# A change to a kernel

A Trainium2 kernel in raw Bass. Each change is traced through the code before it is run; then its result is given, and at the end why.

## The kernel

This version passes the check below. Parts that the changes do not touch are left out, as marked.

~~~python
import itertools
from contextlib import ExitStack
import concourse.bass as bass
from concourse import mybir
F32 = mybir.dt.float32
BF16 = mybir.dt.bfloat16
FP8 = mybir.dt.float8e4
FP16 = mybir.dt.float16
U8 = mybir.dt.uint8
I32 = mybir.dt.int32
ALU = mybir.AluOpType
ACT = mybir.ActivationFunctionType
# ... lines 13 to 15 left out
def bass_gnn_resnorm(nc, x, src, dst, edge_attr, W, b, out):
    N, D = x.shape
    E, ED = edge_attr.shape
    P = 128
    TILES = 8
    GROUP = TILES * P
    GROUPS = -(-E // GROUP)
# ... lines 23 to 32 left out
    EXTRA = ED + 1
    PARTS = 3
    PART_AT = (0, EXTRA, EXTRA + ED)
    WIDE = EXTRA + 2 * ED
    ROW = PARTS * D
    EPS = 1e-5
    DENSE = 20
    SCATTERED = (DENSE * BATCH * E // N - GROUP) // (2 * GROUP) * 2
    LOOSE = GROUPS - SCATTERED
    BLOCKS = -(-N // P)
    CHUNKS = 7
    CHUNK = BLOCKS // CHUNKS
# ... lines 45 to 47 left out
    assert FULL == GROUPS - 1 and TAIL * TILES + FULL * GROUP == E and BATCHES % 2 == 0
    assert BLOCKS == CHUNK * CHUNKS and BLOCKS * P == BATCHES * BATCH and BATCHES == 4 * CHUNKS
# ... lines 50 to 55 left out
    UPPER = -(-DENSE * BATCH // 512)
    assert LINE % STRIDE == 0
# ... lines 58 to 64 left out
    BUILT = DENSE * CHUNKS
    assert CHUNKS * WIDTH == BATCH and COLUMNS <= 512
    POSITIONS = DENSE * CHUNKS
    def need_abs(batch):
        return min(GROUPS, -(-((batch + 1) * BATCH * E // N) // GROUP) + 2)
    def groups_needed(batch):
        return 0 if batch < DENSE - 1 else need_abs(batch) - SCATTERED
    LATE = ((DENSE - 1) // 4, CHUNKS - 1)
    EARLY = tuple(c for c in range(CHUNKS) if c not in LATE)
# ... lines 74 to 76 left out
    first_plan, later_plan = Plan(), Plan()
    LAG = 10
    first_plan.span = POSITIONS + LAG
    later_plan.span = POSITIONS
    first_plan.chunk_at = [None] * LAG + [(d, c) for d in range(DENSE) for c in range(CHUNKS)]
    later_plan.chunk_at = ([(0, c) for c in EARLY] + [(1, c) for c in EARLY] + [(0, c) for c in LATE]
                           + [(1, c) for c in LATE] + [(d, c) for d in range(2, DENSE) for c in range(CHUNKS)])
    first_plan.group_at = [4 + i * (first_plan.span - 18) // (LOOSE - 1) for i in range(LOOSE)]
    later_plan.group_at = [10 + i * (POSITIONS - 13) // (LOOSE - 1) for i in range(LOOSE)]
    for plan in (first_plan, later_plan):
        plan.group_of = {q: i for i, q in enumerate(plan.group_at)}
        assert len(plan.group_of) == LOOSE
        plan.opens = {d: min(q for q, at in enumerate(plan.chunk_at) if at and at[0] == d) for d in range(DENSE)}
        plan.closes = {d: max(q for q, at in enumerate(plan.chunk_at) if at and at[0] == d) for d in range(DENSE)}
        plan.number = [sum(1 for at in plan.chunk_at[:q] if at) for q in range(plan.span)]
    UNITS = []
    for t in range(first_plan.span):
        if t < SCATTERED:
            UNITS.append((t, t, None))
        if t in first_plan.group_of:
            UNITS.append((t, SCATTERED + first_plan.group_of[t], first_plan.group_of[t]))
    assert sorted(g for _, g, _ in UNITS) == list(range(GROUPS))
    UNIT_OF_GROUP = {g: u for u, (_, g, _) in enumerate(UNITS)}
    EDGE_UNIT_AT = {t: u for u, (t, _, i) in enumerate(UNITS) if i is None}
    LOOSE_UNIT_AT = {t: u for u, (t, _, i) in enumerate(UNITS) if i is not None}
    ADDS_AFTER = list(itertools.accumulate(1 if i is None else 3 for _, _, i in UNITS))
    def units_needed(batch):
        return [UNIT_OF_GROUP[g] for g in range(SCATTERED if batch >= DENSE else 0, need_abs(batch))]
    def first_adds(batch):
        return ADDS_AFTER[max(units_needed(batch))]
    first_plan.start, later_plan.start = {}, {}
    ready = {}
    for batch in range(BATCHES):
        sums = max(UNITS[u][0] for u in units_needed(batch)) + 1
        ready[batch] = max(sums, first_plan.closes[batch] + 1) if batch < DENSE else sums
    at = 0
    for batch in sorted(range(BATCHES), key=lambda batch: ready[batch]):
        at = max(ready[batch], at + 4)
        first_plan.start[batch] = at
    for batch in range(BATCHES):
        later_plan.start[batch] = later_plan.closes[batch] + 1 if batch < DENSE else 0
        if groups_needed(batch):
            later_plan.start[batch] = max(later_plan.start[batch],
                                          later_plan.group_at[groups_needed(batch) - 1] + 1)
    for plan in (first_plan, later_plan):
        plan.order = sorted(range(BATCHES), key=lambda batch: plan.start[batch])
    PLANS = [first_plan] + [later_plan] * (LAYERS - 1)
    def trail(layer):
        return max(PLANS[layer].start.values()) + STORE_STEP[layer] + 3 - PLANS[layer].span
    PAIRS = []
    TURN_AT = {CHUNKS * d - 3: d for d in range(1, DENSE)}
    PAIRS.append(("keys", 0))
    for t in range(BUILT):
        if t in TURN_AT:
            PAIRS.append(("keys", TURN_AT[t]))
        PAIRS.extend(("bins", t * PER_WINDOW // 2 + i) for i in range(PER_WINDOW // 2))
    PAIR_OF = {use: u for u, use in enumerate(PAIRS)}
    with ExitStack() as ctx:
# ... lines 135 to 140 left out
        table_x = nc.dram_tensor("table_x", (BATCHES * BATCH, ROW), BF16).ap()
        table_a = nc.dram_tensor("table_a", (BATCHES * BATCH, ROW), BF16).ap()
        table_b = nc.dram_tensor("table_b", (BATCHES * BATCH, ROW), BF16).ap()
        matrix = nc.dram_tensor("matrix", (DENSE * P, CHUNKS * PIECE), U8).ap()
# ... lines 145 to 149 left out
        tables = [table_x, table_a, table_b, table_a, table_b]
# ... lines 151 to 159 left out
        index_all = sb("index_all", [P, LOOSE, TILES], I32)
        cut_index = sb("cut_index", [BINS, DENSE], I32)
        row_parts = sb("row_parts", [P, 2, TILES, ROW], BF16)
        edge_in = sb("edge_in", [P, 2, TILES * ED])
        edge_held = sb("edge_held", [P, 2, TILES * WIDE + D - WIDE])
        edge_f = edge_held[:, :, 0:TILES * WIDE].rearrange("p k (j c) -> p k j c", c=WIDE)
# ... lines 166 to 181 left out
        assert CHUNK * D == 2 * BATCH
# ... lines 183 to 191 left out
        edge_high = edge_bits[:, :, 0:TILES * WIDE].rearrange("p k (j c) -> p k j c", c=WIDE)
# ... lines 193 to 198 left out
        x_i, lane_i, bin_i = (of.bitcast(I32) for of in (x_i, lane_i, bin_i))
        lane_f, x_f = (lane_f0, lane_f1), (x_f0, x_f1)
        key_tile = build[0:BINS, ring_words + 8 * BINS:ring_words + 8 * BINS + P]
        assert ring_words + 8 * BINS + P <= 6 * BATCH
# ... lines 203 to 206 left out
        by_group, at = of_words(sums_own, 0, pairs, 2 * GROUP)
        by_group_f, at = of_words(sums_own, at, pairs, 2 * GROUP)
        hot_low, at = of_words(sums_own, 0, P, hot_words)
        at = max(at, 4 * GROUP)
        dst_i, at = of_words(sums_own, at, P, GROUPS * TILES)
        dst_f, at = of_words(sums_own, at, P, GROUPS * TILES)
        line_f, at = of_words(sums_own, at, P, LINE + HALO)
        key_f, at = of_words(sums_own, at, P, LINE + NEAR_HALO)
        step_f, at = of_words(sums_own, at, P, LINE + HALO)
        hot_high, at = of_words(sums_own, at, P, SAMPLES * UPPER // 2 + 1)
        low_f, at = of_words(sums_own, at, P, SAMPLES)
        high_f, at = of_words(sums_own, at, P, SAMPLES)
        high_i, at = of_words(sums_own, at, P, SAMPLES)
        hist, at = of_words(sums_own, at, P, UPPER)
        prefix_a, at = of_words(sums_own, at, P, UPPER)
        prefix_b, at = of_words(sums_own, at, P, UPPER)
        cuts, at = of_words(sums_own, at, P, UPPER)
        cuts_i, at = of_words(sums_own, at, P, UPPER)
        verdict, at = of_words(sums_own, at, P, 12)
        bounds, at = of_words(sums_own, at, pairs, 6)
        below, at = of_words(sums_own, at, P, P)
        ones, at = of_words(sums_own, at, P, P)
        pad, at = of_words(sums_own, at, 1, P)
        assert at <= NODES
        by_group, dst_i, cuts_i, high_i = (of.bitcast(I32) for of in (by_group, dst_i, cuts_i, high_i))
# ... lines 232 to 235 left out
        line_dst, at = of_words(spare, 0, P, LINE + HALO)
        line_src, at = of_words(spare, at, P, LINE + NEAR_HALO)
        bin_line, at = of_words(spare, at, P, LINE + NEAR_HALO)
        lane_line, at = of_words(spare, at, P, LINE + NEAR_HALO)
        near_32, at = of_words(spare, at, P, GROUPS * TILES)
        least_all, at = of_words(spare, at, P, GROUPS)
        assert at <= SLOTS * PIECE // 4
        line_dst, line_src, bin_line, lane_line = (of.bitcast(I32) for of in (line_dst, line_src, bin_line, lane_line))
        near_32 = near_32.rearrange("p (g j) -> p g j", j=TILES)
        count_far, at = of_words(spare, 0, P, WINDOW)
        far, at = of_words(spare, at, P, 2 * TILES)
        far = far.rearrange("p (k j) -> p k j", k=2)
        wide_row, at = of_words(spare, at, 1, GROUPS)
        wide_row = wide_row.bitcast(I32)
        index, at = of_words(spare, at, P, 2 * TILES)
        index = index.bitcast(I32).rearrange("p (k j) -> p k j", k=2)
        assert at <= LINE + HALO
# ... lines 253 to 262 left out
        names = ("dst_in group_in line_in weights_in const const_i cleared prep least_out least_in "
                 "near_ready onehot_ready summed added group_done edge_spread edge_rest edge_split "
# ... lines 265 to 272 left out
        S = {n: sem(n) for n in names}
        landed = [sem(f"landed{k}") for k in range(2)]
# ... lines 275 to 278 left out
        parts_landed = [sem(f"parts_landed{c}") for c in range(CHUNKS)]
        x_landed = [sem(f"x_landed{k}") for k in range(4)]
        stored = [sem(f"stored{k}") for k in range(2)]
        def before(layer, layers=range(LAYERS)):
# ... lines 283 to 316 left out
        def nodes_of(batch):
            return bass.ds(batch * BATCH, BATCH)
        def whole_phase(stages):
            def step_of(m):
                for step in sorted(stages):
# ... lines 322 to 347 left out
        def x_loads(c):
            return 16 * (c // 4 + 1 + (1 if c == CHUNKS - 1 and N % P else 0))
# ... lines 350 to 353 left out
        def _(sp):
# ... lines 355 to 371 left out
            sp.dma_start(index_all[:, 0:LOOSE - 1, :],
                         src[edges:full].rearrange("(g p j) -> p g j", p=P, j=TILES)).then_inc(S["index_in"], 16)
            sp.dma_start(index_all[0:tail, LOOSE - 1, :],
# ... lines 375 to 384 left out
            for layer in range(LAYERS):
                for half in range(2):
                    c = slice(half * D, (half + 1) * D)
                    if layer < GCN1:
                        loads = [(weights[0:D, layer, c], W[layer][D:2 * D, :]),
                                 (weights[D:2 * D, layer, c], W[layer][0:D, :]),
                                 (edge_w[ED:EXTRA, layer, c], b[layer].rearrange("(o d) -> o d", o=1))]
                        for part in range(PARTS):
                            loads.append((edge_w[PART_AT[part]:PART_AT[part] + ED, layer, c],
                                          W[layer][2 * D:2 * D + ED, :]))
# ... lines 395 to 398 left out
                    for to, of in loads:
                        sp.dma_start(to, of).then_inc(S["weights_in"], 16)
                        n += 1
            assert n == WEIGHT_LOADS
# ... lines 403 to 408 left out
            sp.dma_start(cut_index[:, :], cut_dram[0:DENSE * BINS].rearrange("(d p) -> p d", p=BINS),
# ... lines 410 to 414 left out
            def attributes(u, g, k):
                held = TAIL if isinstance(g, int) and g == FULL else P
                reach_alone(sp, S["edge_spread"], u - 1)
                sp.dma_start(edge_in[0:held, k, :],
                             edge_attr[bass.ds(g * GROUP, held * TILES), :].rearrange("(p j) d -> p (j d)", j=TILES)
# ... lines 420 to 423 left out
            def sources(layer, g, k):
                held = TAIL if isinstance(g, int) and g == FULL else P
                gathers = layer * HALF_GROUPS + (g // 2 if isinstance(g, int) else (g - k) // 2)
                reach_alone(sp, landed[k], gathers * TILES * 16)
                of = src[bass.ds(g * GROUP, held * TILES)]
                sp.dma_start(index[0:held, k, :], of.rearrange("(p j) -> p j", j=TILES)).then_inc(fetched[k], 16)
            def store_of(layer):
                def store(n, k, nodes, last):
                    reach_alone(sp, S["rows_ready"], before(layer) + n + 1)
                    if layer < LAYERS - 1:
                        sp.dma_start(tables[layer + 1][nodes, :].rearrange("(q p) d -> p q d", p=TURN),
# ... lines 435 to 446 left out
            def counts_load(j):
# ... lines 448 to 452 left out
                if layer == 0:
                    for k in range(2):
                        sp.wait_ge(window_stored[k], 16 * len(range(k, (batch + 1) * CHUNKS, 2)))
# ... lines 456 to 458 left out
                rows = matrix[batch * P:(batch + 1) * P, :].rearrange("l (v s) -> l v s", v=CHUNKS)
                sp.dma_start(counts[:, slot, :].bitcast(U8).rearrange("p (v s) -> p v s", v=CHUNKS),
                             rows[:, :, c * CHUNK * WIDTH:(c + 1) * CHUNK * WIDTH]).then_inc(counts_landed[slot], 16)
            def window_store(w):
                batch, v = divmod(w, CHUNKS)
# ... lines 464 to 466 left out
            def parts_load(layer, c):
                for k, value in enumerate(stores_of(layer - 1, batches_of(c))):
                    reach(sp, stored[k], value)
                sp.dma_start(parts[:, c * CHUNK:(c + 1) * CHUNK, :], table_chunk(tables[layer], c)
# ... lines 471 to 476 left out
            def first_attributes(t):
                for of, at in ((LOOSE_UNIT_AT, t + 1), (EDGE_UNIT_AT, t + 2)):
                    if at in of:
                        u = of[at]
# ... lines 481 to 488 left out
                    for g in range(2):
                        sources(layer, g, g)
                    rounds(sp, lambda pair: [sources(layer, pair * 2 + k, k) for k in range(2)], 1, GROUPS // 2 - 1)
                    for g in range(GROUPS - 2, GROUPS):
                        sources(layer, g, g % 2)
                    def stores(m):
                        for k in range(2):
                            store_of(layer)(m * 2 + k, k, nodes_of(m * 2 + k),
                                            isinstance(m, int) and m * 2 + k == BATCHES - 1)
                    rounds(sp, stores, 0, HALF - 1)
                    stores(HALF - 1)
            with sp.If(is_uneven < 1):
                issued = 0
                for t in (-2, -1):
                    first_attributes(t)
                for layer in range(LAYERS):
                    plan = PLANS[layer]
                    for q in range(plan.span):
                        if layer and q < trail(layer - 1):
                            stores_at(layer - 1, PLANS[layer - 1].span + q)
                        stores_at(layer, q)
                        if layer == 0:
                            first_attributes(q)
                            if q < BUILT:
                                window_store(q)
                        at = q + (2 if layer == 0 else SLOTS)
                        until = layer * POSITIONS + (plan.number[at] + 1 if at < plan.span else
                                                     POSITIONS + at - plan.span + 1)
                        if layer == 0 and at < LAG:
                            until = 0
                        while issued < min(until, LAYERS * POSITIONS):
                            counts_load(issued)
                            issued += 1
                        c = q - (plan.span - CHUNKS)
                        if layer < LAYERS - 1 and c in EARLY:
                            sp.wait_ge(S["counts_used"], layer * POSITIONS + plan.number[q] + 1)
                            parts_load(layer + 1, c)
                for q in range(trail(LAYERS - 1)):
                    stores_at(LAYERS - 1, POSITIONS + q)
            sp.wait_ge(stored[0], 16 * LAYERS * HALF)
            sp.wait_ge(stored[1], 16 * LAYERS * HALF)
            sp.wait_ge(S["tail_stored"], 16)
        @block.gpsimd
        def _(pool):
            pool.iota(count_i[:, 0:P], pattern=[[1, P]], base=0, channel_multiplier=0).then_inc(S["const_i"], 1)
            pool.wait_ge(S["const"], 2)
            pool.iota(count_i[:, 0:P], pattern=[[1, P]], base=0, channel_multiplier=-1).then_inc(S["const_i"], 1)
            pool.wait_ge(S["const"], 4)
            pool.iota(count_i[0:WIDE, 0:P], pattern=[[0, P]], base=0, channel_multiplier=1).then_inc(S["const_i"], 1)
            pool.wait_ge(S["const"], 6)
            pool.iota(count_i[:, 0:COLUMNS], pattern=[[1, COLUMNS]], base=0, channel_multiplier=0).then_inc(S["const_i"], 1)
            def gather(layer, k, of_tile):
                for j in range(TILES):
                    pool.indirect_dma_start(
                        out=row_parts[:, k, j, :], out_offset=None, in_=tables[layer],
                        in_offset=bass.IndirectOffsetOnAxis(ap=of_tile(j), axis=0),
                    ).then_inc(landed[k], 16)
            def gather_keys(d):
                reach(pool, S["key_turned"], d)
                pool.indirect_dma_start(
                    out=key_tile[:, :], out_offset=None, in_=key_rows,
                    in_offset=bass.IndirectOffsetOnAxis(ap=cut_index[:, d:d + 1], axis=0),
                ).then_inc(S["key_landed"], 16)
            def gather_uneven(layer):
                def gather_group(g, k):
                    gathers = layer * HALF_GROUPS + (g // 2 if isinstance(g, int) else (g - k) // 2)
                    reach_alone(pool, fetched[k], gathers * 16 + 16)
                    reach_alone(pool, S["group_done"], UNEVEN.first(layer) + g - 1)
                    gather(layer, k, lambda j: index[:, k, j:j + 1])
                return gather_group
            pool.wait_ge(S["uneven_ready"], 1)
            pool.wait_ge(S["cuts_in"], 16)
            pool.wait_ge(S["index_in"], 32)
            is_uneven = pool.value_load(uneven[0:1, 0:1], min_val=0, max_val=1)
            with pool.If(is_uneven > 0):
                pool.wait_ge(S["x_stored"], 16 * CHUNKS)
                for layer in range(LAYERS):
                    for k in range(2):
                        reach(pool, stored[k], 16 * layer * HALF)
# ... lines 568 to 583 stand in the diff
                    for i in range(LOOSE):
                        pool.wait_ge(S["summed"], EVEN.first(layer) + i - 1)
                        gather(layer, i % 2, lambda j: index_all[:, i, j:j + 1])
        @block.scalar
        def _(act):
            def spread_edges(spent):
                def spread(u, k):
                    landings = u // 2 if isinstance(u, int) else (u - k) // 2
                    reach(act, edge_landed[k], landings * 16 + 16)
                    reach(act, spent, u - 1)
                    act.copy(edge_f[:, k, :, 0:ED], edge_in[:, k, :].rearrange("p (j d) -> p j d", d=ED)
                             ).then_inc(S["edge_spread"], 1)
                return spread
            def stages(way, layer):
                bank = [way.bank(layer, k) for k in range(2)]
                base = before(layer)
                ln = before(layer, (LN1, LN2))
                sq = before(layer, (LN1, GCN1, LN2))
                def hold_degree(n, k, nodes):
                    reach(act, S["deg_ready"], base + n + 1)
                    reach(act, S["own_ready"], base + n - 1)
                    act.copy(d_stage[:, k, :], side[bank[k]][:, 0:BATCH]).then_inc(S["deg_held"], 1)
                def degree_root(n, k, nodes):
                    reach(act, S["result_ready"], base + n - 1)
                    reach(act, S["deg_ready"], base + n + 1)
                    act.activation(d_stage[:, k, :], side[bank[k]][:, 0:BATCH], ACT.Sqrt,
                                   bias=shift[:, 0:1]).then_inc(S["deg_held"], 1)
                def clear_sums(n, k, nodes):
                    reach_alone(act, S["conv_ready"], base + n + 1)
                    act.copy(sums_own[0:D, nodes], zeros[0:D, :].to_broadcast((D, BATCH))
                             ).then_inc(S["cleared_sums"], 1)
                def relu_and_clear(n, k, nodes):
                    reach(act, S["conv_ready"], base + n + 1)
                    reach(act, S["turned_ready"], base + n - 1)
                    act.activation(h_stage[:, k, :], conv[bank[k]][0:D, 0:BATCH], ACT.Relu).then_inc(S["result_ready"], 1)
                    clear_sums(n, k, nodes)
                def hold_relu_and_clear(n, k, nodes):
                    hold_degree(n, k, nodes)
                    relu_and_clear(n, k, nodes)
                def root_and_clear(n, k, nodes):
                    degree_root(n, k, nodes)
                    clear_sums(n, k, nodes)
                def square(n, k, nodes):
                    reach(act, S["centered"], ln + n + 1)
                    reach(act, S["rstd_ready"], ln + n - 1)
                    act.activation(q_stage[D:2 * D, k, :], conv[bank[k]][0:D, 0:BATCH],
                                   ACT.Square).then_inc(S["squared"], 1)
                def square_and_root(n, k, nodes):
                    square(n, k, nodes)
                    degree_root(n, k, nodes)
                def deviation(n, k, nodes):
                    reach(act, S["variance"], ln + n + 1)
                    act.activation(q_stage[:, k, :], side[bank[k]][:, 0:BATCH], ACT.Sqrt,
                                   bias=shift[:, 1:2]).then_inc(S["var_root"], 1)
                def gcn_relu(n, k, nodes):
                    reach(act, S["scaled"], sq + n + 1)
                    reach(act, S["result_ready"], base + n - 1)
                    reach(act, S["own_ready"], base + n - 1)
                    act.activation(q_stage[:, k, :], r_stage[:, k, :], ACT.Relu,
                                   bias=bias[:, 0:1]).then_inc(S["squared"], 1)
                def part_high(n, k, nodes):
                    reach(act, S["turned_ready"], base + n + 1)
                    reach_alone(act, stored[k], 16 * layer * HALF + (n // 2 if isinstance(n, int) else (n - k) // 2) * 16)
                    act.copy(turned_parts[:, k, :, 0:D],
                             side[bank[k]][0:TURN, 0:TURNS * D].rearrange("p (q d) -> p q d", d=D)
                             ).then_inc(S["part_high"], 1)
                def part_mid(n, k, nodes):
                    reach(act, S["part_rest"], base + n + 1)
                    act.copy(turned_parts[:, k, :, D:2 * D], turned[:, k, :, :]).then_inc(S["part_mid"], 1)
                def rows(n, k, nodes):
                    reach(act, S["turned_ready"], base + n + 1)
                    reach_alone(act, stored[k], 16 * layer * HALF + (n // 2 if isinstance(n, int) else (n - k) // 2) * 16)
                    act.copy(turned[:, k, :, :].rearrange("p q d -> p (q d)"),
                             side[bank[k]][0:TURN, 0:TURNS * D]).then_inc(S["rows_ready"], 1)
                return {0: {1: hold_degree, 2: relu_and_clear, 3: part_high, 4: part_mid},
                        1: {1: hold_relu_and_clear, 2: part_high, 3: part_mid},
                        LN1: {1: clear_sums, 2: square_and_root, 3: deviation, 5: part_high, 6: part_mid},
                        GCN1: {1: root_and_clear, 2: gcn_relu, 3: part_high, 4: part_mid},
                        LN2: {1: degree_root, 3: square, 4: deviation, 6: rows}}[layer]
# ... lines 663 to 675 left out
            for c in range(CHUNKS):
# ... lines 677 to 688 left out
                if c + 4 < CHUNKS:
# ... lines 690 to 703 left out
            with act.If(is_uneven < 1):
                spread = spread_edges(S["summed"])
# ... lines 706 to 715 left out
                def late_parts(layer, c):
# ... lines 717 to 719 left out
                    act.dma_start(parts[:, c * CHUNK:(c + 1) * CHUNK, :], table_chunk(tables[layer], c)
                                  ).then_inc(parts_landed[c], 16)
                spread(0, 0)
                for t in range(first_plan.span):
                    steps_at(stages(EVEN, 0), first_plan, t)
# ... lines 725 to 727 left out
                    if t in LOOSE_UNIT_AT:
                        spread(LOOSE_UNIT_AT[t], LOOSE_UNIT_AT[t] % 2)
# ... lines 730 to 732 left out
                    if t + 1 in EDGE_UNIT_AT:
                        spread(EDGE_UNIT_AT[t + 1], EDGE_UNIT_AT[t + 1] % 2)
# ... lines 735 to 737 left out
                for layer in range(1, LAYERS):
                    last = PLANS[layer - 1]
                    for q in range(POSITIONS):
                        if q < trail(layer - 1):
                            steps_at(stages(EVEN, layer - 1), last, last.span + q)
                            for c in LATE:
                                finished = max(last.start[n] for n in batches_of(c)) + STORE_STEP[layer - 1] + 1
                                if q == max(finished - last.span, 0):
# ... lines 746 to 750 left out
        def _(dve):
# ... lines 752 to 754 left out
            dve.memset(index_all[:, LOOSE - 1, :], 0).then_inc(S["cleared"], 1)
# ... lines 756 to 769 left out
            dve.tensor_scalar(deg_row[:, :], count_i[0:WIDE, 0:P], float(ED), None, ALU.is_equal).then_inc(S["const"], 1)
# ... lines 771 to 776 left out
            dve.memset(edge_f[:, :, :, ED:EXTRA], 1.0).then_inc(S["const"], 1)
# ... lines 778 to 789 left out
            dve.tensor_tensor(bounds[:, 2:4], bounds[:, 2:4], bounds[:, 0:2], ALU.subtract).then_inc(S["prep"], 1)
# ... lines 791 to 826 left out
            of, to = prefix_a, prefix_b
            shift_by = 1
            while shift_by < UPPER:
                then(dve.tensor_copy(to[:, 0:shift_by], of[:, 0:shift_by]))
                then(dve.tensor_tensor(to[:, shift_by:UPPER], of[:, shift_by:UPPER], of[:, 0:UPPER - shift_by], ALU.add))
                of, to = to, of
                shift_by *= 2
            then(dve.tensor_tensor(cuts, pair_bank[1][:, 1, 0:UPPER], of, ALU.add))
# ... lines 835 to 839 left out
            then(dve.tensor_tensor(to[:, 0:UPPER - 1], cuts[:, 1:UPPER], cuts[:, 0:UPPER - 1], ALU.subtract))
            then(dve.tensor_reduce(verdict[:, 0:1], to[:, 0:UPPER - 1], AX.X, ALU.min))
            then(dve.tensor_reduce(verdict[:, 1:2], hist, AX.X, ALU.max))
            then(dve.tensor_tensor(step_f[:, own], line_f[:, one], line_f[:, own], ALU.subtract))
            then(dve.tensor_reduce(verdict[:, 2:3], step_f[:, own], AX.X, ALU.min))
            then(dve.tensor_tensor(step_f[:, own], line_f[:, off], line_f[:, own], ALU.subtract))
# ... lines 846 to 856 left out
            then(dve.tensor_scalar(verdict[:, 4:5], verdict[:, 4:5], float(DENSE * BATCH), None, ALU.is_ge))
# ... lines 858 to 864 left out
            dve.tensor_tensor(near_32, dst_f.rearrange("p (g j) -> p g j", j=TILES),
                              least_all.unsqueeze(2).to_broadcast((P, GROUPS, TILES)),
                              ALU.subtract).then_inc(S["near_ready"], 1)
# ... lines 868 to 873 left out
            for (first, nodes), (last, _) in zip(floors, floors[1:] + [(GROUPS, 0)]):
# ... lines 875 to 882 left out
            for c in range(CHUNKS):
# ... lines 884 to 886 left out
                dve.tensor_tensor(table_in[c % 4], table_in[c % 4], parts[:, blocks, 0:D],
                                  ALU.subtract).then_inc(S["x_rest"], 1)
                dve.wait_ge(S["x_mid"], c + 1)
                dve.tensor_tensor(parts[:, blocks, 2 * D:3 * D], table_in[c % 4], parts[:, blocks, D:2 * D],
                                  ALU.subtract).then_inc(S["x_low"], 1)
# ... lines 892 to 898 left out
            def of_group(targets, g):
                return targets[:, bass.ds(g, 1), :].rearrange("p o j -> p (o j)")
# ... lines 901 to 904 left out
            def add_edges(bank, at, done, column=0):
                to = edge_resid[0:WIDE, bass.ds(at, WINDOW)]
                dve.tensor_tensor(to, bank[0:WIDE, column:column + WINDOW], to, ALU.add).then_inc(done, 1)
            def add_rows(bank, at, done, count_before):
                to = sums_own[0:D, bass.ds(at, WINDOW)]
# ... lines 910 to 912 left out
            def group_place(g):
                return dve.value_load(least_row[0:1, bass.ds(g, 1)], min_val=0, max_val=N - 1)
            def add(way, layer, g, k):
                held = g if layer is None else way.adds(layer) + g * 2
                reach(dve, S["summed"], (0 if layer is None else way.first(layer)) + g + 1)
# ... lines 918 to 923 left out
            def add_unit(u):
                held = ADDS_AFTER[u - 1] if u else 0
                dve.wait_ge(S["summed"], u + 1)
# ... lines 927 to 933 left out
            def add_far(layer, g):
# ... lines 935 to 937 left out
                wide = dve.value_load(wide_row[0:1, bass.ds(g, 1)], min_val=0, max_val=1)
                with dve.If(wide > 0):
                    reach(dve, S["added"], held)
                    dve.tensor_scalar(far[:, 0, :], of_group(near_32, g), least_all[:, bass.ds(g, 1)], 1.0,
# ... lines 942 to 969 left out
            def split_edges(u, k):
                high, mid, low = (edge_f[:, k, :, at:at + ED] for at in PART_AT)
                reach(dve, S["edge_spread"], u + 1)
                dve.tensor_tensor(mid, high, edge_high[:, k, :, 0:ED], ALU.subtract).then_inc(S["edge_rest"], 1)
                reach(dve, S["edge_rest"], u + 1)
                dve.tensor_tensor(low, mid, edge_high[:, k, :, PART_AT[1]:PART_AT[1] + ED], ALU.subtract
                                  ).then_inc(S["edge_split"], 1)
            def uneven_edges(g, k):
# ... lines 978 to 981 left out
                split_edges(g, k)
# ... lines 983 to 994 left out
            def stages(way, layer):
# ... lines 996 to 1054 left out
                    inverse_root(n, k, nodes)
                    reach(dve, S["conv_ready"], base + n + 1)
                    reach(dve, S["dinv_ready"], sq + n + 1)
                    reach(dve, S["centered"], ln + n - 1)
                    dve.tensor_tensor(d_stage[:, k, :], conv[bank[k]][:, 0:BATCH], dinv[:, k, :],
                                      ALU.mult).then_inc(S["scaled_first"], 1)
                    reach(dve, S["scaled_first"], n + 1)
                    dve.scalar_tensor_tensor(out=r_stage[D:2 * D, k, :], in0=d_stage[D:2 * D, k, :],
                                             scalar=bias[D:2 * D, 1:2], in1=edge_resid[D:2 * D, nodes],
                                             op0=ALU.add, op1=ALU.add).then_inc(S["scaled"], 1)
                def last_result(n, k, nodes):
                    norm(n, k)
                    reach(dve, S["turned_ready"], base + n - 1)
                    dve.tensor_tensor(h_stage[:, k, :], conv[bank[k]][0:D, 0:BATCH], d_stage[0:D, k, :],
                                      ALU.mult).then_inc(S["result_ready"], 1)
                def part_rest(n, k, nodes):
                    reach(dve, S["part_high"], base + n + 1)
                    dve.tensor_tensor(turned[:, k, :, :],
                                      side[bank[k]][0:TURN, 0:TURNS * D].rearrange("p (q d) -> p q d", d=D),
                                      turned_parts[:, k, :, 0:D], ALU.subtract).then_inc(S["part_rest"], 1)
                def part_low(n, k, nodes):
                    reach(dve, S["part_mid"], base + n + 1)
                    dve.tensor_tensor(turned_parts[:, k, :, 2 * D:3 * D], turned[:, k, :, :],
                                      turned_parts[:, k, :, D:2 * D], ALU.subtract).then_inc(S["rows_ready"], 1)
                return {0: {1: own_term, 2: own_next, 3: part_rest, 4: part_low},
                        1: {1: own_next, 2: part_rest, 3: part_low},
                        LN1: {1: residual, 2: inverse_root, 3: normalize, 5: part_rest, 6: part_low},
                        GCN1: {1: scale, 2: gcn_result, 3: part_rest, 4: part_low},
                        LN2: {1: scale_and_residual, 4: last_result}}[layer]
            dve.wait_ge(S["zeroed"], 2)
            is_uneven = dve.value_load(uneven[0:1, 0:1], min_val=0, max_val=1)
            with dve.If(is_uneven > 0):
                all_pairs(dve, uneven_edges, 0, GROUPS // 2)
                last_sums(None)
                for layer in range(LAYERS):
                    if layer:
                        dve.wait_ge(S["cleared_sums"], layer * BATCHES)
                    all_pairs(dve, uneven_group(layer), 0, GROUPS // 2)
                    last_sums(layer)
                    step_of = whole_phase(stages(UNEVEN, layer))
                    step_of(0)
                    rounds(dve, step_of, 1, HALF)
            with dve.If(is_uneven < 1):
                done = [0]
                def next_step(ins):
                    ins.then_inc(S["decode_step"], 1)
                    done[0] += 1
                    dve.wait_ge(S["decode_step"], done[0])
                def decode(d):
                    turned_keys = pair_bank[PAIR_OF["keys", d] % 2][:, 0, 0:BINS]
                    dve.wait_ge(S["key_turned"], d + 1)
                    dve.tensor_copy(key_i, turned_keys).then_inc(S["decoded"], 1)
                    dve.wait_ge(S["decoded"], d + 1)
                    next_step(dve.tensor_scalar(x_i, key_i, 511, None, ALU.bitwise_and))
                    next_step(dve.tensor_scalar(lane_i, key_i, 9, P - 1, ALU.logical_shift_right, ALU.bitwise_and))
                    next_step(dve.tensor_scalar(bin_i, key_i, 16, None, ALU.logical_shift_right))
                    next_step(dve.tensor_copy(x_f[d % 2], x_i))
                    first = d * BINS % P
                    middle = min(BINS, P - first)
                    for begin, end, of in ((0, middle, first), (middle, BINS, first - P)):
                        if begin < end:
                            next_step(dve.scalar_tensor_tensor(
                                out=outside[:, begin:end], in0=bin_i[:, begin:end], scalar=-float(of),
                                in1=count_16[:, begin:end], op0=ALU.add, op1=ALU.not_equal))
                    next_step(dve.scalar_tensor_tensor(out=lane_f[d % 2], in0=outside, scalar=float(2 * P),
                                                       in1=lane_i, op0=ALU.mult, op1=ALU.add))
                def hot_bin(t, i):
                    d, v = divmod(t, CHUNKS)
                    b = v * PER_WINDOW + i
                    number = t * PER_WINDOW + i
                    slot = number % RING
                    reach(dve, S["bin_done"], number - RING + 1)
                    dve.tensor_scalar(ring[:, slot, 0:P], count_16[:, :], lane_f[d % 2][:, b:b + 1], None,
                                      ALU.is_equal).then_inc(S["bin_hot"], 1)
                    dve.tensor_scalar(ring[:, slot, P:P + COLUMNS], iota_x[:, :], x_f[d % 2][:, b:b + 1], None,
                                      ALU.is_equal).then_inc(S["bin_hot"], 1)
                def four_bins(t, i):
                    if t < BUILT:
                        for j in range(4):
# ... lines 1134 to 1140 stand in the diff
                    plan = PLANS[layer]
                    reach(dve, S["counts_used"], layer * POSITIONS + plan.number[plan.closes[batch]] + 1)
                    reach(dve, S["added"], added)
                    bank = dense_sum[0 if layer == 0 else D0 % 2]
                    dve.tensor_tensor(to, bank[0:D, 0:BATCH], to, ALU.add).then_inc(S["dense_added"], 1)
                    dve.wait_ge(S["dense_added"], D0 * 2 + 1)
                    dve.tensor_tensor(to, bank[D:2 * D, 0:BATCH], to, ALU.add).then_inc(S["dense_added"], 1)
                    dve.wait_ge(S["dense_added"], D0 * 2 + 2)
                def adds_at(layer, q, added):
                    for batch in range(DENSE):
                        if PLANS[layer].closes[batch] + 1 == q:
                            add_dense(layer, batch, added)
                added = 0
                decode(0)
                unit(0)
                for t in range(first_plan.span):
                    adds_at(0, t, added)
                    four_bins(t, 0)
                    if t in TURN_AT:
                        decode(TURN_AT[t])
                    four_bins(t, 1)
                    for of, at in ((LOOSE_UNIT_AT, t - 1), (EDGE_UNIT_AT, t)):
                        if at in of:
                            add_unit(of[at])
                            added = ADDS_AFTER[of[at]]
                    if t in LOOSE_UNIT_AT:
                        unit(LOOSE_UNIT_AT[t])
                    four_bins(t, 2)
                    if t + 1 in EDGE_UNIT_AT:
                        unit(EDGE_UNIT_AT[t + 1])
                    four_bins(t, 3)
                    steps_at(stages(EVEN, 0), first_plan, t)
                for layer in range(1, LAYERS):
                    last = PLANS[layer - 1]
                    for q in range(POSITIONS):
                        if q < trail(layer - 1):
                            adds_at(layer - 1, last.span + q, added)
                        if q == later_plan.group_at[0]:
                            dve.wait_ge(S["cleared_sums"], layer * BATCHES)
                        if q - 1 in later_plan.group_of:
                            i = later_plan.group_of[q - 1]
                            add(EVEN, layer, i, i % 2)
                            added = EVEN.adds(layer) + 2 * i + 2
                        if q + 1 in later_plan.group_of:
                            i = later_plan.group_of[q + 1]
                            hot_group(S["summed"], EVEN.first(layer) + i, SCATTERED + i, i % 2)
                        adds_at(layer, q, added)
                        if q < trail(layer - 1):
                            steps_at(stages(EVEN, layer - 1), last, last.span + q)
                        steps_at(stages(EVEN, layer), later_plan, q)
                for q in range(trail(LAYERS - 1)):
                    adds_at(LAYERS - 1, POSITIONS + q, added)
                    steps_at(stages(EVEN, LAYERS - 1), later_plan, POSITIONS + q)
        @block.tensor
        def _(pe):
            pe.wait_ge(S["const"], CONSTANTS)
            for c in range(CHUNKS):
                pe.wait_ge(x_landed[c % 4], x_loads(c))
                for q in range(4):
                    reach(pe, S["x_taken"], 4 * (c - 1) + q + 1)
                    blocks = range(q * 4, min(q * 4 + 4, CHUNK))
                    for i in blocks:
                        ins = pe.transpose(x_banks[q][0:D, (i - q * 4) * P:(i - q * 4 + 1) * P],
                                           table_in[c % 4][:, i, :], ident[:, :])
                    ins.then_inc(S["x_turned"], 1)
                if c == 1:
                    pe.wait_ge(S["hist_hot"], 2)
                    for i in range(SAMPLES):
                        ins = pe.matmul(pair_bank[0][:, 0, 0:UPPER], hot_low[:, i, :], hot_high[:, i, :],
                                        start=i == 0, stop=i == SAMPLES - 1)
                    ins.then_inc(S["hist_summed"], 1)
                    pe.wait_ge(S["hist_held"], 1)
                    pe.matmul(pair_bank[1][:, 0, 0:UPPER], ones, hist, start=True, stop=True)
                    pe.matmul(pair_bank[1][:, 1, 0:UPPER], below, hist, start=True, stop=True
                              ).then_inc(S["prefix_ready"], 1)
            pe.wait_ge(S["x_taken"], 4 * CHUNKS)
            pe.wait_ge(S["weights_in"], 16 * WEIGHT_LOADS)
            pe.wait_ge(S["row_done"], 2)
# ... lines 1219 to 1224 left out
            def high_sums(bank, k, hot, rows):
                for j in range(TILES):
                    pe.matmul(bank[:, 0:WINDOW], row_parts[:, rows, j, 0:2 * D], hot[:, j, :], start=j == 0, stop=False)
            def low_sums(bank, k, hot, rows):
                for j in range(TILES):
                    column = slice((j % 2) * D, (j % 2 + 1) * D)
                    ins = pe.matmul(bank[column, 0:WINDOW], row_parts[:, rows, j, 2 * D:3 * D], hot[:, j, :],
# ... lines 1232 to 1238 left out
            def sum_far(layer, first, g, k):
                wide = pe.value_load(wide_row[0:1, bass.ds(g, 1)], min_val=0, max_val=1)
# ... lines 1241 to 1246 left out
                reach(pe, S["summed"], first + g + 1)
                pe.sem_inc(S["group_done"], 1)
            def sums(layer):
                def group(g, k):
                    first = 0 if layer is None else UNEVEN.first(layer)
                    reach(pe, S["onehot_ready"], first + g + 1)
                    if layer is None:
                        reach(pe, S["added"], g - 1)
                        reach(pe, S["edge_split"], g + 1)
                    else:
                        reach(pe, S["added"], UNEVEN.adds(layer) + g * 2 - 2)
                        landings = layer * HALF_GROUPS + (g // 2 if isinstance(g, int) else (g - k) // 2)
                        reach_alone(pe, landed[k], landings * TILES * 16 + TILES * 16)
                    sum_tiles(layer, window[k], k, onehot[:, k, :, :]).then_inc(S["summed"], 1)
                    sum_far(layer, first, g, k)
                return group
            def stages(way, layer):
# ... lines 1264 to 1267 left out
                def gate(n):
# ... lines 1269 to 1271 left out
                    if batch < DENSE:
                        reach(pe, S["dense_added"], (layer * DENSE + batch + 1) * 2)
# ... lines 1274 to 1338 left out
            with pe.If(is_uneven < 1):
                def pair_free(use):
                    if use > 1:
                        what, number = PAIRS[use - 2]
                        if what == "bins":
# ... lines 1344 to 1367 left out
                def dense_of(layer, batch):
                    bank = dense_sum[0 if layer == 0 else (layer * DENSE + batch) % 2]
                    return bank[:, 0:BATCH].rearrange("p (v c) -> p v c", c=WIDTH)
                def counts_of(slot, i):
                    held = counts[:, slot, :].rearrange("p (v b c) -> p v b c", v=CHUNKS, b=CHUNK)
                    return held[:, :, i, :]
                def chunk_ready(layer, q):
# ... lines 1375 to 1377 left out
                    D0 = layer * DENSE + batch
# ... lines 1379 to 1382 left out
                    if q == plan.opens[batch]:
                        reach(pe, S["dense_added"], 2 * (D0 if layer == 0 else max(D0 - 1, DENSE)))
# ... lines 1385 to 1394 left out
                def first_position(t):
                    has_chunk = first_plan.chunk_at[t] is not None
                    if t in TURN_AT:
                        turn_keys(TURN_AT[t])
                    if t in EDGE_UNIT_AT:
                        u = EDGE_UNIT_AT[t]
                        pe.wait_ge(S["onehot_ready"], u + 1)
                        pe.wait_ge(S["edge_split"], u + 1)
                        if t - 1 in EDGE_UNIT_AT:
                            reach(pe, S["added"], ADDS_AFTER[EDGE_UNIT_AT[t - 1]])
                        edge_sums(window[0], u % 2, onehot[:, u % 2, :, :], 2 * WINDOW).then_inc(S["summed"], 1)
# ... lines 1406 to 1412 left out
                    loose = LOOSE_UNIT_AT.get(t)
                    if loose is not None:
# ... lines 1415 to 1417 left out
                        pe.wait_ge(S["edge_split"], loose + 1)
                        if i:
                            reach(pe, S["added"], ADDS_AFTER[LOOSE_UNIT_AT[first_plan.group_at[i - 1]]])
                        pe.wait_ge(landed[i % 2], (i // 2 + 1) * TILES * 16)
# ... lines 1422 to 1424 left out
                    if loose is not None:
                        low_sums(window[0], k, onehot[:, k, :, :], i % 2)
                        edge_sums(window[0], k, onehot[:, k, :, :], WINDOW).then_inc(S["summed"], 1)
                def position(layer, q):
# ... lines 1429 to 1431 left out
                    if q in later_plan.group_of:
# ... lines 1433 to 1436 left out
                        pe.wait_ge(landed[k], (layer * LOOSE // 2 + g // 2 + 1) * TILES * 16)
                        high_sums(window[k], k, onehot[:, k, :, :], k)
                    chunk_low(layer, q)
                    if q in later_plan.group_of:
                        low_sums(window[k], k, onehot[:, k, :, :], k).then_inc(S["summed"], 1)
                turn_keys(0)
                for t in range(first_plan.span):
                    first_position(t)
                    steps_at(stages(EVEN, 0), first_plan, t)
                pe.wait_ge(S["evicted"], BUILT * PER_WINDOW // 2)
                for layer in range(1, LAYERS):
                    last = PLANS[layer - 1]
                    for q in range(POSITIONS):
                        position(layer, q)
                        if q < trail(layer - 1):
                            steps_at(stages(EVEN, layer - 1), last, last.span + q)
# ... lines 1453 to 1474 left out
~~~

## The check

Each version is built for the chip and then run in the instruction-level simulator with its race detector on. The run must end, and the outputs must be finite and agree with the reference within bounds. A version can fail by a data race, a semaphore race, a deadlock, NaN or inf, wrong values, a read of memory that it has not written, or a refusal by the build. The simulator fills memory that was never written with NaN and refuses most reads of bytes that still belong to an earlier tile.

## Change 1, to the kernel above

~~~diff
--- before.py
+++ after.py
@@ -568,16 +568,33 @@
                     all_pairs(pool, gather_uneven(layer), 0, GROUPS // 2)
             with pool.If(is_uneven < 1):
                 pool.wait_ge(S["x_stored"], 16 * CHUNKS)
+                def split_edges(u):
+                    high, mid, low = (edge_f[:, u % 2, :, at:at + ED] for at in PART_AT)
+                    pool.wait_ge(S["edge_spread"], u + 1)
+                    pool.tensor_tensor(mid, high, edge_high[:, u % 2, :, 0:ED], ALU.subtract).then_inc(S["edge_rest"], 1)
+                    pool.wait_ge(S["edge_rest"], u + 1)
+                    pool.tensor_tensor(low, mid, edge_high[:, u % 2, :, PART_AT[1]:PART_AT[1] + ED], ALU.subtract
+                                       ).then_inc(S["edge_split"], 1)
+                def gather_tile(i, j):
+                    if i > 1 and j == 0:
+                        pool.wait_ge(S["summed"], LOOSE_UNIT_AT[first_plan.group_at[i - 2]] + 1)
+                    pool.indirect_dma_start(
+                        out=row_parts[:, i % 2, j, :], out_offset=None, in_=tables[0],
+                        in_offset=bass.IndirectOffsetOnAxis(ap=index_all[:, i, j:j + 1], axis=0),
+                    ).then_inc(landed[i % 2], 16)
                 gather_keys(0)
-                released = [(CHUNKS * (d - 1) - 3, 0, d) for d in range(1, DENSE)]
-                released += [(first_plan.group_at[i - 2] if i > 1 else -1, 1, i) for i in range(LOOSE)]
-                for _, what, i in sorted(released):
-                    if what == 0:
-                        gather_keys(i)
-                    else:
-                        if i > 1:
-                            pool.wait_ge(S["summed"], LOOSE_UNIT_AT[first_plan.group_at[i - 2]] + 1)
-                        gather(0, i % 2, lambda j: index_all[:, i, j:j + 1])
+                tile = 0
+                for t in range(-1, first_plan.span):
+                    for of in (LOOSE_UNIT_AT, EDGE_UNIT_AT):
+                        if t + 1 in of:
+                            split_edges(of[t + 1])
+                    if t + CHUNKS + 3 in TURN_AT:
+                        gather_keys(TURN_AT[t + CHUNKS + 3])
+                    until = min(tile + TILES // 2, LOOSE * TILES)
+                    while tile < until and (tile < 2 * TILES or first_plan.group_at[tile // TILES - 2] < t):
+                        gather_tile(tile // TILES, tile % TILES)
+                        tile += 1
+                assert tile == LOOSE * TILES
                 for layer in range(1, LAYERS):
                     for k in range(2):
                         reach(pool, stored[k], 16 * layer * HALF)
@@ -1134,7 +1151,6 @@
                             hot_bin(t, 4 * i + j)
                 def unit(u):
                     hot_group(S["summed"], u, UNITS[u][1], u % 2)
-                    split_edges(u, u % 2)
                 def add_dense(layer, batch, added):
                     to = sums_own[0:D, nodes_of(batch)]
                     D0 = layer * DENSE + batch
~~~

### Trace

1. The diff, in order.
 - Pool, even path: a new `split_edges(u)` writes `mid` and `low` of `edge_f` (slot u % 2), reads `edge_high`, waits `edge_spread` and `edge_rest`, and increments `edge_rest` and `edge_split`.
 - Pool: a new `gather_tile(i, j)` writes `row_parts[:, i % 2, j, :]`, waits `summed` at j == 0, and increments `landed[i % 2]`.
 - Pool: the sorted `released` list goes. A loop over t = -1 .. span-1 replaces it, with splits at t + 1, a key gather when `t + CHUNKS + 3 in TURN_AT`, and up to 4 tiles.
 - Vector: `unit(u)` loses its `split_edges(u, u % 2)`.

2. Are the operands legal on the Pool engine? `edge_in` and `edge_held` are allocated through `sb`, and `edge_high` is a narrower view. All are SBUF, none is PSUM, and the op is an elementwise subtract. The Trainium skill ("GPSIMD Engine Reference") says that consecutive Pool instructions are no barrier between cores, but each core serves its own 16 partitions. `low` reads `mid` on the same partitions, and `pool.wait_ge(S["edge_rest"], u + 1)` stands between them. Legality closes here.

3. Who orders the reuse of the `edge_f` slot? The scalar engine's `spread` waits `reach(act, spent, u - 1)` on `summed`. The sum of unit u-2 waits `edge_split`, so the Pool splits of u-2 precede the overwrite. The tensor engine waits `edge_split >= u + 1` before reading. A count threshold names unit u only if splits are issued in unit order, so the order needs a check in step 8.

4. Do the tile gathers keep their count and guards? Group i starts only when `first_plan.group_at[i - 2] < t`, and waits for `summed` past that unit at j == 0. Tiles j = 1..7 follow on the same queue. Per group, 8 increments of 16 land on `landed[i % 2]`, matching `(i // 2 + 1) * TILES * 16`. Tiles 0..15 go at t = -1, 0, 1, 2, and group 2 starts at t = 5, since `group_at[0]` = 4. The last `group_at` is 4 + 132 = 136 with span 150. Whether `assert tile == LOOSE * TILES` holds depends on LOOSE, whose value comes from N and E, not printed. With spacing of 2 positions or more it keeps pace. No fault is shown here.

5. Are all key gathers issued, and when? CHUNKS = 7, so `TURN_AT = {CHUNKS * d - 3: d ...}` has keys 4 (d = 1), 11 (d = 2), 18 (d = 3), up to 130 (d = 19).
 The old list released d at 7(d-1) - 3: -3, 4, 11, and so on, and every d from 1 to 19 appeared.
 The new test is t + 10 in TURN_AT. For d = 1 that needs t = -6, but the loop begins at t = -1, where t + 10 = 9. t = 0 gives 10 and t = 1 gives 11, which is d = 2. A middle trip, d = 10, has key 67 and t = 57. The last, d = 19, has t = 120.
 So `gather_keys(1)` is never called. After `gather_keys(0)` the next call is `gather_keys(2)`, at t = 1.

6. What does `gather_keys(2)` wait for? `reach(pool, S["key_turned"], d)` with d = 2, which is two completed turns. The tensor engine does `turn_keys(0)` before its loop and `turn_keys(TURN_AT[4])`, which is `turn_keys(1)`, at position 4. The body of `turn_keys` is left out, so its wait on `key_landed` is not visible. The position alone can be tested instead.
 Pool trips: t = -1 splits the unit at 0, t = 0 the one at 1, and t = 1 the one at 2; then t = 1 stops on `key_turned >= 2`. Three splits are issued by then.
 The tensor engine at position 3 executes `pe.wait_ge(S["edge_split"], u + 1)` with u = 3, which is a wait for 4, if 3 < SCATTERED. The fourth split belongs to Pool trip t = 2, behind the blocked wait. The tensor engine therefore never reaches position 4, `key_turned` stays at 1, and both stop.
 The same holds for later d: the gather at 7d - 13 wants the turn at 7d - 10, while splits have been issued only up to position 7d - 12.

7. Is SCATTERED above 3? It is `(DENSE * BATCH * E // N - GROUP) // (2 * GROUP) * 2`, and DENSE * BATCH is 20 of 28 batches, so roughly five sevenths of the edge groups less one. Only a graph of under about eight groups would escape, and E is not printed. Even in that case key row 1 is missing: cut 1 is never fetched, so turn 1 either waits for ever on the missing landing or turns stale keys. The first is what a count on `key_landed` gives, each gather adding 16.

8. Back to the order question of step 3. UNITS appends the edge unit of t before the loose unit of t. At t = 4, with SCATTERED > 4, edge unit 4 and loose unit 5 share the position. The Pool loop runs `for of in (LOOSE_UNIT_AT, EDGE_UNIT_AT)` with the same t + 1 = 4, so `split_edges(5)` comes before `split_edges(4)`. Four earlier splits leave `edge_rest` at 4. Even were the `edge_spread` wait of `split_edges(5)` passed, the first subtract would make it 5, and `pool.wait_ge(S["edge_rest"], u + 1)` wants 6. Only Pool increments it on this path now, so this hangs as well. The vector and scalar loops avoid it by taking loose at t and edge at t + 1; `first_attributes` uses t + 1 and t + 2. The new loop has no such stagger. This is a second, independent hang, met at trip t = 3 if trip t = 1 were passed.

9. Does removing the vector split lose another guard? `add_unit` and `hot_group` keep their `summed` waits, and the uneven path still calls the vector `split_edges`. `edge_spread` was waited there only for the split itself. Nothing printed reads `edge_f` on the vector engine in the even path afterwards, so no race shows before the stall.

10. Weighing. The earliest fault is at Pool trip t = 1: it waits for a second key turn that sits at tensor position 4, while position 3 needs a split that Pool has not issued. It does not depend on timing. The skipped `gather_keys(1)` and the swapped unit order at position 4 each lead to the same kind of stop. The forecast is that the run stalls with Pool on `key_turned` and the tensor engine on `edge_split`.

Verdict before the run: it deadlocks (chance of passing: 4 in 100).

### Result

The version deadlocked.

~~~text
DeadlockException: Deadlock detected!
simulate(): machine quiescent with 9 timeline(s) still parked — deadlock:
  Core 0: PE waits for PL, PL waits for PE.
  The program has branches, so an instruction said to be still to come may never run.
  Core 0: PE is stuck at I-41115 (EventSemaphore, just before kernel.py:1238): edge_split (Sem117) is 3 and must be >= 4. PL I-4023 (TensorTensor, kernel.py:576) would add 1, but comes 11 instructions after I-4006, where PL is stuck; 192 more instructions would add to it.
  Core 0: PL is stuck at I-4006 (RegisterMove, just before kernel.py:548): key_turned (Sem172) is 1 and must be >= 2. PE I-41166 (Matmult, kernel.py:1367) would add 1, but comes 34 instructions after I-41115, where PE is stuck; 18 more instructions would add to it.
  Core 0: ACT is stuck at I-12754 (EventSemaphore, just before kernel.py:730): bin_done (Sem176) is 48 and must be >= 50. PE I-41126 (Matmult, kernel.py:1376) would add 1, but comes 10 instructions after I-41115, where PE is stuck; 2191 more instructions would add to it.
  Core 0: DVE is stuck at I-20821 (TensorScalarPtr, kernel.py:1144): bin_done (Sem176) is 48 and must be >= 49. PE I-41126 (Matmult, kernel.py:1376) would add 1, but comes 10 instructions after I-41115, where PE is stuck; 2191 more instructions would add to it.
  Core 0: SP is stuck at I-586 (DMACopy, 
~~~

## Trying a fix

Steps 5, 6 and 8 found it. PE's edge_split is 3 and needs 4, PL's key_turned is 1 and needs 2: `t + CHUNKS + 3` gathers key 2 early and skips key 1. Step 8's loose-before-edge order is mended too. The SP line is cut off.

~~~diff
--- before.py
+++ after.py
@@ -584,11 +584,12 @@
                     ).then_inc(landed[i % 2], 16)
                 gather_keys(0)
+                gather_keys(1)
                 tile = 0
                 for t in range(-1, first_plan.span):
-                    for of in (LOOSE_UNIT_AT, EDGE_UNIT_AT):
-                        if t + 1 in of:
-                            split_edges(of[t + 1])
-                    if t + CHUNKS + 3 in TURN_AT:
-                        gather_keys(TURN_AT[t + CHUNKS + 3])
+                    for of, at in ((LOOSE_UNIT_AT, t), (EDGE_UNIT_AT, t + 1)):
+                        if at in of:
+                            split_edges(of[at])
+                    if t + CHUNKS in TURN_AT:
+                        gather_keys(TURN_AT[t + CHUNKS])
                     until = min(tile + TILES // 2, LOOSE * TILES)
                     while tile < until and (tile < 2 * TILES or first_plan.group_at[tile // TILES - 2] < t):
~~~

Key 1 now follows turn 0, which precedes the tensor loop. Key d from 2 on is gathered at trip 7(d-1) - 3, after the splits that let the tensor engine reach turn d-1. Loose at t, then edge at t + 1, gives unit order and matches the scalar spreads. The gathers issue by the trips that need them if loose groups stand two positions apart. The risk is a race that the stall hid, where the vector split once ordered other work. Chance of passing: 80 in 100.

The patched version passed the check.

The run confirms that the three mends together pass, and that no race showed where the vector split had once ordered other work; the patched version was not run on a chip. No mend was tested alone. The patch cures the order of work and keeps the splits and paced gathers on Pool. It gives up some lookahead: keys from 2 on go three trips later than the change had them, and loose splits one trip later.

## Why change 1 failed

The deciding rule comes from the code: a wait blocks everything that follows it on its in-order queue. Before the change the vector engine made the edge splits, so a Pool blocked on a key turn withheld none of them. The cycle lies in the program's own semaphores, so a chip would hang too.

The trace in hindsight. Step 6 decided it, with the right trip, counts and pair of engines.

Its "The same holds for later d" needs a unit at position 7d - 11, which depends on the unprinted values of SCATTERED and LOOSE; it was not run for later d. Steps 5 and 7, on the missing key 1, follow from the loop start; what turn 1 would do rests on the left-out body of `turn_keys`. Step 8's second hang follows from the code if SCATTERED exceeds 4. It was not run. The patched version has neither that swapped order nor the gap at key 1. Step 4's open doubt over `assert tile == LOOSE * TILES` is settled: the failing version was built and ran until it stalled, and the patched version passed.

To carry over. When work moves onto an in-order queue that already holds waits, count at each such wait what the engine being waited on still needs from later on that same queue. Check also that a shifted trigger test still covers its first case, and that units sharing a position keep the order their counts assume.
